# Redistribution of the weight-exactness checks over the Vector engine's program, with a third scratch row for their output

A Trainium2 kernel in raw Bass, reviewed for correctness before it was run.

## The reference

~~~python
import numpy as np
import jax
import jax.numpy as jnp
def _softmax(x, axis=-1):
    return jax.nn.softmax(x, axis=axis)
def _gelu(x):
    return jax.nn.gelu(x, approximate=True)
def _silu(x):
    return jax.nn.silu(x)
def _sigmoid(x):
    return jax.nn.sigmoid(x)
def _layernorm(x, axis=-1, eps=1e-05):
    m = jnp.mean(x, axis=axis, keepdims=True)
    v = jnp.var(x, axis=axis, keepdims=True)
    return (x - m) / jnp.sqrt(v + eps)
def _scatter_add(tgt, idx, src, axis=0):
    return tgt.at[idx].add(src)
def _segment_sum(src, seg, n):
    return jax.ops.segment_sum(src, seg, n)
kernel_name = 'mk_flamingo_gated_d1_seqx_r4_43e1e3'
def setup_inputs(seed: int=0):
    np.random.seed(seed)
    _w = jnp.asarray
    def _rec_inputs():
        import jax
        import jax.numpy as jnp
        _rk = jax.random.key(seed)
        x = -0.000125 + 0.9999 * jax.random.normal(jax.random.fold_in(_rk, 1), (2, 512, 1024), jnp.float32)
        _lenS = 512 - jax.random.randint(jax.random.fold_in(_rk, 7), (2,), 0, max(1, 512 // 4) + 1, jnp.int32)
        _lenS2 = 1024 - jax.random.randint(jax.random.fold_in(_rk, 8), (2,), 0, max(1, 1024 // 4) + 1, jnp.int32)
        _ctx_4096P = jax.random.normal(jax.random.fold_in(_rk, 11), (2, 16, 1024), jnp.float32)
        _ctx_4096c = jax.random.dirichlet(jax.random.fold_in(_rk, 511), 0.3 * jnp.ones((16,), jnp.float32), (2, 1024))
        _ctx_4096t = jnp.einsum('bsk,bkd->bsd', _ctx_4096c, _ctx_4096P)
        _ctx_4096t = _ctx_4096t * jax.lax.rsqrt(jnp.mean(jnp.square(_ctx_4096t)) + 1e-12) * 0.953939
        ctx_4096 = -5.72187e-05 + 0.999849 * (_ctx_4096t + 0.3 * jax.random.normal(jax.random.fold_in(_rk, 611), (2, 1024, 1024), jnp.float32))
        _g = jax.random.normal(jax.random.fold_in(_rk, 9001), (2, 1), jnp.float32)
        _g = jnp.sign(_g) * jnp.maximum(jnp.abs(_g), 1.0) + (_g == 0) * 1.0
        g_xattn = _g[0]
        g_ffn = _g[1]
        return (x, ctx_4096, g_xattn, g_ffn)
    x, ctx_4096, g_xattn, g_ffn = _rec_inputs()
    def _L0_xattn_setup():
        import jax, jax.numpy as jnp
        import numpy as np
        QMIN = 0.0
        QMAX = 255.0
        def fake_quant(x, scale, zp):
            s = scale.reshape(())
            z = zp.reshape(())
            q = jnp.clip(jnp.round(x / s + z), QMIN, QMAX)
            return (q - z) * s
        key = jax.random.key(seed)
        k1, k2 = jax.random.split(key)
        B, M, K, N = (4, 512, 1024, 1024)
        x1 = jax.random.normal(k1, (B, M, K), dtype=jnp.float32)
        x2 = jax.random.normal(k2, (B, K, N), dtype=jnp.float32)
        x1_scale = jnp.full((1,), 8.0 / 255.0, dtype=jnp.float32)
        x1_zp = jnp.full((1,), 128.0, dtype=jnp.float32)
        x2_scale = jnp.full((1,), 8.0 / 255.0, dtype=jnp.float32)
        x2_zp = jnp.full((1,), 128.0, dtype=jnp.float32)
        return {'x1': x1, 'x2': x2, 'x1_scale': x1_scale, 'x1_zp': x1_zp, 'x2_scale': x2_scale, 'x2_zp': x2_zp}
    _L0_xattn_all = _L0_xattn_setup()
    _L0_xattn_in = {k: v for k, v in _L0_xattn_all.items() if k in ('x1_scale', 'x1_zp', 'x2_scale', 'x2_zp')}
    del _L0_xattn_all
    def _L0_ffn_setup():
        import jax, jax.numpy as jnp
        import numpy as np
        def _simulate_fp8_e4m3(w):
            return w.astype(jnp.float8_e4m3fn).astype(jnp.float32)
        key = jax.random.key(seed)
        k_x, k_w, k_s, k_b = jax.random.split(key, 4)
        B, S, D_in, D_out = (4, 512, 1024, 1024)
        x = jax.random.normal(k_x, (B, S, D_in), dtype=jnp.bfloat16)
        w_real = jax.random.normal(k_w, (D_out, D_in), dtype=jnp.float32) * 0.02
        weight_scale = jnp.array([0.001], dtype=jnp.float32)
        weight = _simulate_fp8_e4m3(w_real / weight_scale)
        bias = jax.random.normal(k_b, (D_out,), dtype=jnp.float32) * 0.02
        return {'x': x, 'weight': weight, 'weight_scale': weight_scale, 'bias': bias}
    _L0_ffn_all = _L0_ffn_setup()
    _L0_ffn_in = {k: v for k, v in _L0_ffn_all.items() if k in ('weight', 'weight_scale', 'bias')}
    del _L0_ffn_all
    return {'x': x, 'ctx_4096': ctx_4096, 'g_xattn': g_xattn, 'g_ffn': g_ffn, 'L0_xattn_x1_scale': _L0_xattn_in['x1_scale'], 'L0_xattn_x1_zp': _L0_xattn_in['x1_zp'], 'L0_xattn_x2_scale': _L0_xattn_in['x2_scale'], 'L0_xattn_x2_zp': _L0_xattn_in['x2_zp'], 'L0_ffn_weight': _L0_ffn_in['weight'], 'L0_ffn_weight_scale': _L0_ffn_in['weight_scale'], 'L0_ffn_bias': _L0_ffn_in['bias']}
def reference(x, ctx_4096, g_xattn, g_ffn, L0_xattn_x1_scale, L0_xattn_x1_zp, L0_xattn_x2_scale, L0_xattn_x2_zp, L0_ffn_weight, L0_ffn_weight_scale, L0_ffn_bias):
    import jax
    import jax.numpy as jnp
    def _L0_xattn_ref(x1, x2, x1_scale, x1_zp, x2_scale, x2_zp):
        import jax, jax.numpy as jnp
        import numpy as np
        QMIN = 0.0
        QMAX = 255.0
        def fake_quant(x, scale, zp):
            s = scale.reshape(())
            z = zp.reshape(())
            q = jnp.clip(jnp.round(x / s + z), QMIN, QMAX)
            return (q - z) * s
        q1 = fake_quant(x1, x1_scale, x1_zp)
        q2 = fake_quant(x2, x2_scale, x2_zp)
        return jnp.matmul(q1, q2)
    def _L0_ffn_ref(x, weight, weight_scale, bias):
        import jax, jax.numpy as jnp
        import numpy as np
        def _simulate_fp8_e4m3(w):
            return w.astype(jnp.float8_e4m3fn).astype(jnp.float32)
        out_dtype = x.dtype
        w_deq = (weight * weight_scale).astype(out_dtype)
        out = jnp.einsum('bsi,oi->bso', x, w_deq)
        out = out + bias.astype(out_dtype)
        return out.astype(out_dtype)
    x = x + jnp.tanh(g_xattn[0]) * _L0_xattn_ref(_layernorm(x, axis=-1), ctx_4096, L0_xattn_x1_scale, L0_xattn_x1_zp, L0_xattn_x2_scale, L0_xattn_x2_zp)
    x = x + jnp.tanh(g_ffn[0]) * _L0_ffn_ref(_layernorm(x, axis=-1), L0_ffn_weight, L0_ffn_weight_scale, L0_ffn_bias)
    return x
_drawn_inputs = setup_inputs
def setup_inputs(seed=0):
    import zlib
    import numpy as np
    out = dict(_drawn_inputs(seed))
    spreads = {}
    factors = {'L0_ffn_bias': 64.0}
    for name, (base, spread) in spreads.items():
        noise = np.random.default_rng([zlib.crc32(name.encode()), seed]).standard_normal(out[name].shape)
        drawn = base * np.exp(spread * noise) if base else spread * noise
        out[name] = jnp.asarray(drawn.astype(out[name].dtype))
    for name, factor in factors.items():
        out[name] = (out[name] * factor).astype(out[name].dtype)
    return out
~~~

## The kernel before

This version passed the check below.

~~~python
import concourse.bass as bass
from concourse import mybir
from contextlib import ExitStack
def gated_quant_matmul_ffn_kernel(nc, x, ctx_kv, w_t, bias, params, out):
    fp32, bf16, fp16, u8 = mybir.dt.float32, mybir.dt.bfloat16, mybir.dt.float16, mybir.dt.uint8
    ALU = mybir.AluOpType
    ACT = mybir.ActivationFunctionType
    P = 128
    BATCH, SEQ, D = x.shape
    KT = D // P
    TPB = SEQ // P
    NT = BATCH * TPB
    HB = 512
    NH = D // HB
    KH = KT // NH
    EPS = 1e-5
    RING = 4
    SPLIT = 4
    LOOP = range(2, NT - 2)
    WARM = (26, 30)
    LIFT = 2.0 ** 10
    x_rows = x.rearrange("b (t p) d -> (b t) p d", p=P)
    out_rows = out.rearrange("b (t p) d -> (b t) p d", p=P)
    ctx_rows = ctx_kv.rearrange("b (k p) n -> b k p n", p=P)
    w_rows = w_t.rearrange("(k p) n -> k p n", p=P)
    def half(h):
        return slice(h * HB, (h + 1) * HB)
    def slot(t):
        return bass.ds(t, 1)
    def k_half(rows, h):
        return rows[:, h * KH:(h + 1) * KH, :].rearrange("p k m -> p (k m)")
    stack = ExitStack()
    with stack:
        def sb(name, shape, dt):
            return stack.enter_context(nc.sbuf_tensor(name, shape, dt))
        def pb(name, shape, dt):
            return stack.enter_context(nc.psum_tensor(name, shape, dt))
        def sem(name):
            return stack.enter_context(nc.semaphore(name))
        y = sb("y", [P, NT, D], fp32)
        x_u8 = sb("x_u8", [P, 2, D], u8)
        x_q = sb("x_q", [P, 2, D], bf16)
        norm = sb("norm", [P, D], fp32)
        ctx_raw = sb("ctx_raw", [P, KT, D], fp32)
        ctx_u8 = sb("ctx_u8", [P, RING, D], u8)
        ctx_q = sb("ctx_q", [P, KT, D], bf16)
        w_raw = sb("w_raw", [P, KT, D], fp32)
        w16 = sb("w16", [P, KT, D], fp16)
        aT = sb("aT", [P, NT, KT, P], bf16)
        n_hi = sb("n_hi", [P, NT, KT, P], fp16)
        n_lo = sb("n_lo", [P, NT, KT, P], fp16)
        bias_row = sb("bias_row", [1, D], fp32)
        ones_row = sb("ones_row", [1, P], fp32)
        bias_g = sb("bias_g", [P, D], fp32)
        ident = sb("ident", [P, P], fp32)
        ident_bf = sb("ident_bf", [P, P], bf16)
        par = sb("par", [P, 7], fp32)
        g1, g2, scale1, scale2, zero1, zero2, ws = (par[:, i:i + 1] for i in range(7))
        tanh_g = sb("tanh_g", [P, 2], fp32)
        inv2 = sb("inv2", [P, 1], fp32)
        nzero2 = sb("nzero2", [P, 1], fp32)
        scale1_sq = sb("scale1_sq", [P, 1], fp32)
        scale_product = sb("scale_product", [P, 1], fp32)
        att_unit = sb("att_unit", [P, 1], fp32)
        ffn_unit = sb("ffn_unit", [P, 1], fp32)
        neg_half = sb("neg_half", [P, 1], fp32)
        x_stats = sb("x_stats", [P, NT, NH, 6], fp32)
        x_mv = sb("x_mv", [P, NT, 2], fp32)
        x_var = sb("x_var", [P, NT], fp32)
        x_alpha = sb("x_alpha", [P, NT], fp32)
        x_gamma = sb("x_gamma", [P, NT], fp32)
        y_stats = sb("y_stats", [P, 2, NH, 6], fp32)
        y_mv = sb("y_mv", [P, 2, 2], fp32)
        y_var = sb("y_var", [P, 2], fp32)
        y_alpha = sb("y_alpha", [P, 2], fp32)
        ones_col = sb("ones_col", [P, 1], fp32)
        zeros_u8 = sb("zeros_u8", [P, 2], u8)
        w_differs = sb("w_differs", [P, 2, D], u8)
        inexact = sb("inexact", [P, KT + 2], fp32)
        inexact_sum = sb("inexact_sum", [1, 1], mybir.dt.int32)
        rowsT = sb("rowsT", [P, D], fp32)
        att_bank, ffn_bank, yT_bank = pb("att_bank", [P, D], fp32), pb("ffn_bank", [P, D], fp32), pb("yT_bank", [P, D], fp32)
        xT_bank = pb("xT_bank", [P, 2, D], bf16)
        first_banks = (att_bank, yT_bank, ffn_bank)
        params_in, bias_in = sem("params_in"), sem("bias_in")
        x_in = [sem(f"x_in{i}") for i in range(NT)]
        ctx_in = [sem(f"ctx_in{i}") for i in range(KT)]
        w_in = [sem(f"w_in{i}") for i in range(KT)]
        out_written = sem("out_written")
        pool_const, ident_ready = sem("pool_const"), sem("ident_ready")
        tanh_ready, par_chain, par_ready = sem("tanh_ready"), sem("par_chain"), sem("par_ready")
        bias_spread, bias_ready = sem("bias_spread"), sem("bias_ready")
        x_stats_ready, x_mv_ready, x_coef_ready = sem("x_stats_ready"), sem("x_mv_ready"), sem("x_coef_ready")
        x_u8_ready, x_q_ready, xT_ready, aT_ready = sem("x_u8_ready"), sem("x_q_ready"), sem("xT_ready"), sem("aT_ready")
        ctx_u8_ready, ctx_q_pool, ctx_q_dve = sem("ctx_u8_ready"), sem("ctx_q_pool"), sem("ctx_q_dve")
        w16_pool, w16_act = sem("w16_pool"), sem("w16_act")
        att_done, y_ready, y_stats_ready, y_mv_ready = sem("att_done"), sem("y_ready"), sem("y_stats_ready"), sem("y_mv_ready")
        y_coef_ready, norm_ready, yT_ready = sem("y_coef_ready"), sem("norm_ready"), sem("yT_ready")
        hi_ready, lo_ready, y_bias_ready = sem("hi_ready"), sem("lo_ready"), sem("y_bias_ready")
        ffn_done, out_ready = sem("ffn_done"), sem("out_ready")
        x_var_ready, x_alpha_ready, y_var_ready = sem("x_var_ready"), sem("x_alpha_ready"), sem("y_var_ready")
        zeros_checked, w_checked = sem("zeros_checked"), sem("w_checked")
        inexact_counted, inexact_ready = sem("inexact_counted"), sem("inexact_ready")
        gen_x_in, gen_ctx_in, gen_out_written = sem("gen_x_in"), sem("gen_ctx_in"), sem("gen_out_written")
        gen_ctx_u8_ready, gen_ctx_ready, gen_x_u8_ready = sem("gen_ctx_u8_ready"), sem("gen_ctx_ready"), sem("gen_x_u8_ready")
        gen_norm_ready, gen_normT_ready, gen_rowsT_ready = sem("gen_norm_ready"), sem("gen_normT_ready"), sem("gen_rowsT_ready")
        gen_att_done, gen_y_ready, gen_stats_ready = sem("gen_att_done"), sem("gen_y_ready"), sem("gen_stats_ready")
        gen_mv_ready, gen_var_ready, gen_coef_ready = sem("gen_mv_ready"), sem("gen_var_ready"), sem("gen_coef_ready")
        gen_bias_ready, gen_ffn_done, gen_out_ready = sem("gen_bias_ready"), sem("gen_ffn_done"), sem("gen_out_ready")
        dve_gate, pool_gate = sem("dve_gate"), sem("pool_gate")
        def any_inexact(engine):
            engine.wait_ge(inexact_ready, 1)
            return engine.value_load(inexact_sum[0:1, 0:1]) > 0
        block = stack.enter_context(nc.Block())
        @block.sync
        def _(sp):
            def load_x(t):
                sp.dma_start(y[:, t, :], x_rows[t]).then_inc(x_in[t], 16)
            def load_ctx(b, k):
                if b == 1:
                    sp.wait_ge(ctx_u8_ready, k + 1)
                sp.dma_start(ctx_raw[:, k, :], ctx_rows[b, k]).then_inc(ctx_in[k], 16)
            sp.dma_start(par[:, :], params).then_inc(params_in, 16)
            sp.dma_start(bias_row[:, :], bias).then_inc(bias_in, 16)
            for t in range(3):
                load_x(t)
            for k in range(KT - 2):
                load_ctx(0, k)
            load_x(3)
            for k in range(KT - 2, KT):
                load_ctx(0, k)
            for k in range(KT):
                sp.dma_start(w_raw[:, k, :], w_rows[k]).then_inc(w_in[k], 16)
            load_x(TPB)
            for k in range(KT):
                load_ctx(1, k)
            for t in range(TPB + 1, NT):
                load_x(t)
            with sp.Fori(0, NT) as t:
                for h in range(NH):
                    sp.wait_ge(out_ready, NH * t + h + 1)
                    sp.dma_start(out_rows[t][:, half(h)], y[:, t, half(h)]).then_inc(out_written, 16)
            general = any_inexact(sp)
            sp.wait_ge(out_written, 16 * NT * NH)
            with sp.If(general):
                sp.dma_start(y[:, :, :], x_rows.rearrange("t p d -> p t d")).then_inc(gen_x_in, 16)
                for b in range(BATCH):
                    if b > 0:
                        sp.wait_ge(gen_att_done, TPB * b)
                    sp.dma_start(ctx_raw[:, :, :], ctx_rows[b].rearrange("k p n -> p k n")).then_inc(gen_ctx_in, 16)
                with sp.Fori(0, NT) as t:
                    sp.wait_ge(gen_out_ready, t + 1)
                    sp.dma_start(out_rows[t], y[:, t, :]).then_inc(gen_out_written, 16)
                sp.wait_ge(gen_out_written, 16 * NT)
        @block.gpsimd
        def _(pool):
            nc.gpsimd.memset(neg_half[:, :], -0.5).then_inc(pool_const, 1)
            nc.gpsimd.memset(ones_row[:, :], 1.0).then_inc(pool_const, 1)
            nc.gpsimd.memset(ones_col[:, :], 1.0).then_inc(pool_const, 1)
            nc.gpsimd.memset(ident[:, :], 0.0).then_inc(pool_const, 1)
            pool.wait_ge(pool_const, 4)
            nc.gpsimd.affine_select(out=ident[:, :], in_=ident[:, :], compare_op=ALU.not_equal, fill=1.0, base=0,
                                    pattern=[[-1, P]], channel_multiplier=1).then_inc(pool_const, 1)
            pool.wait_ge(pool_const, 5)
            nc.gpsimd.tensor_copy(ident_bf[:, :], ident[:, :]).then_inc(ident_ready, 1)
            def x_coefficients(t):
                pool.wait_ge(x_mv_ready, t + 1)
                nc.gpsimd.tensor_scalar(x_var[:, t:t + 1], x_mv[:, t, 1:2], EPS, scale1_sq[:, :], ALU.add,
                                        ALU.mult).then_inc(x_var_ready, 1)
                pool.wait_ge(x_var_ready, t + 1)
                nc.gpsimd.tensor_tensor(x_alpha[:, t:t + 1], x_var[:, t:t + 1], neg_half[:, :],
                                        ALU.pow).then_inc(x_alpha_ready, 1)
                pool.wait_ge(x_alpha_ready, t + 1)
                nc.gpsimd.tensor_scalar(x_gamma[:, t:t + 1], x_mv[:, t, 0:1], x_alpha[:, t:t + 1], zero1, ALU.mult,
                                        ALU.subtract).then_inc(x_coef_ready, 1)
            def y_coefficients(t, s):
                pool.wait_ge(y_mv_ready, t + 1)
                pool.sem_inc(pool_gate)
                nc.gpsimd.tensor_scalar(y_var[:, s:s + 1], y_mv[:, s, 1:2], EPS, LIFT ** -2, ALU.add,
                                        ALU.mult).then_inc(y_var_ready, 1)
                pool.wait_ge(y_var_ready, t + 1)
                nc.gpsimd.tensor_tensor(y_alpha[:, s:s + 1], y_var[:, s:s + 1], neg_half[:, :],
                                        ALU.pow).then_inc(y_coef_ready, 1)
            def centre_ctx(b, k):
                pool.wait_ge(ctx_u8_ready, KT * b + k + 1)
                nc.gpsimd.tensor_scalar(ctx_q[:, k, :], ctx_u8[:, k % RING, :], nzero2[:, :], 1.0, ALU.add,
                                        ALU.mult).then_inc(ctx_q_pool, 1)
            def cast_w(k):
                pool.wait_ge(w_in[k], 16)
                nc.gpsimd.tensor_scalar(w16[:, k, :], w_raw[:, k, :], 1.0, 1.0, ALU.mult,
                                        ALU.mult).then_inc(w16_pool, 1)
            def add_bias(t):
                pool.wait_ge(norm_ready, t + 1)
                nc.gpsimd.tensor_tensor(y[:, t, :], y[:, t, :], bias_g[:, :], ALU.add).then_inc(y_bias_ready, 1)
            pool.wait_ge(par_ready, 1)
            for t in range(3):
                x_coefficients(t)
            for k in range(SPLIT):
                centre_ctx(0, k)
            x_coefficients(3)
            for k in range(3):
                cast_w(k)
            y_coefficients(0, 0)
            cast_w(3)
            cast_w(4)
            y_coefficients(1, 1)
            cast_w(5)
            pool.wait_ge(bias_ready, 1)
            add_bias(0)
            pool.wait_ge(att_done, TPB)
            centre_ctx(1, 0)
            y_coefficients(2, 0)
            centre_ctx(1, 1)
            add_bias(1)
            centre_ctx(1, 2)
            centre_ctx(1, 3)
            y_coefficients(3, 1)
            x_coefficients(TPB)
            centre_ctx(1, 4)
            centre_ctx(1, 5)
            centre_ctx(1, 6)
            add_bias(2)
            centre_ctx(1, 7)
            for t in range(TPB + 1, NT):
                x_coefficients(t)
            add_bias(3)
            y_coefficients(TPB, 0)
            with pool.Fori(LOOP.start + 1, LOOP.stop) as t:
                add_bias(t + 1)
                y_coefficients(t + 2, 0)
            add_bias(NT - 1)
            with pool.If(any_inexact(pool)):
                with pool.Fori(0, NT) as t:
                    pool.wait_ge(gen_mv_ready, t + 1)
                    pool.sem_inc(pool_gate)
                    nc.gpsimd.tensor_scalar(y_var[:, 0:1], y_mv[:, 0, 1:2], EPS, LIFT ** -2, ALU.add,
                                            ALU.mult).then_inc(gen_var_ready, 1)
                    pool.wait_ge(gen_var_ready, t + 1)
                    nc.gpsimd.tensor_tensor(y_alpha[:, 0:1], y_var[:, 0:1], neg_half[:, :],
                                            ALU.pow).then_inc(gen_coef_ready, 1)
        @block.scalar
        def _(act):
            act.wait_ge(params_in, 16)
            nc.scalar.activation(tanh_g[:, :], par[:, 0:2], ACT.Tanh).then_inc(tanh_ready, 1)
            act.wait_ge(tanh_ready, 1)
            act.wait_ge(bias_spread, 1)
            nc.scalar.activation(bias_g[:, :], ffn_bank[:, :], ACT.Copy, scale=tanh_g[:, 1:2]).then_inc(bias_ready, 1)
            def quantise_ctx(b, k):
                act.wait_ge(ctx_in[k], 16 * (b + 1))
                if b == 0 and k >= RING:
                    act.wait_ge(ctx_q_pool, k - RING + 1)
                if b == 1 and k < RING:
                    act.wait_ge(ctx_q_dve, k + 1)
                if b == 1 and k >= RING:
                    act.wait_ge(ctx_q_pool, SPLIT + k - RING + 1)
                nc.scalar.activation(ctx_u8[:, k % RING, :], ctx_raw[:, k, :], ACT.Identity, bias=zero2,
                                     scale=inv2[:, :]).then_inc(ctx_u8_ready, 1)
            def cast_w(k):
                act.wait_ge(w_in[k], 16)
                nc.scalar.copy(w16[:, k, :], w_raw[:, k, :]).then_inc(w16_act, 1)
            def keep_xT(t, s):
                act.wait_ge(xT_ready, t + 1)
                nc.scalar.copy(aT[:, t, :, :].rearrange("p k m -> p (k m)"), xT_bank[:, s, :]).then_inc(aT_ready, 1)
            def keep_high(t):
                for h in range(NH):
                    act.wait_ge(yT_ready, NH * t + h + 1)
                    nc.scalar.copy(k_half(n_hi[:, t], h), yT_bank[:, half(h)]).then_inc(hi_ready, 1)
            act.wait_ge(par_ready, 1)
            quantise_ctx(0, 0)
            keep_xT(0, 0)
            quantise_ctx(0, 1)
            keep_xT(1, 1)
            quantise_ctx(0, 2)
            quantise_ctx(0, 3)
            keep_xT(2, 0)
            for k in range(4, KT):
                quantise_ctx(0, k)
            keep_xT(3, 1)
            keep_high(0)
            cast_w(6)
            cast_w(7)
            quantise_ctx(1, 0)
            quantise_ctx(1, 1)
            keep_high(1)
            for k in range(2, 7):
                quantise_ctx(1, k)
            keep_high(2)
            quantise_ctx(1, 7)
            with act.Fori(LOOP.start, LOOP.stop) as t:
                keep_high(t + 1)
                keep_xT(t + 2, 0)
            keep_high(NT - 1)
        @block.vector
        def _(dve):
            dve.wait_ge(params_in, 16)
            nc.vector.reciprocal(inv2[:, :], scale2).then_inc(par_chain, 1)
            nc.vector.tensor_tensor(scale_product[:, :], scale1, scale2, ALU.mult).then_inc(par_chain, 1)
            nc.vector.tensor_tensor(scale1_sq[:, :], scale1, scale1, ALU.mult).then_inc(par_chain, 1)
            nc.vector.tensor_scalar(nzero2[:, :], zero2, -1.0, None, ALU.mult).then_inc(par_chain, 1)
            dve.wait_ge(tanh_ready, 1)
            dve.wait_ge(par_chain, 4)
            nc.vector.tensor_tensor(att_unit[:, :], scale_product[:, :], tanh_g[:, 0:1], ALU.mult).then_inc(par_chain, 1)
            nc.vector.tensor_scalar(ffn_unit[:, :], tanh_g[:, 1:2], ws, 1.0 / LIFT, ALU.mult,
                                    ALU.mult).then_inc(par_ready, 1)
            def x_statistics(t):
                dve.wait_ge(x_in[t], 16)
                for h in range(NH):
                    nc.vector.bn_stats(x_stats[:, t, h, :], y[:, t, half(h)]).then_inc(x_stats_ready, 1)
                dve.wait_ge(x_stats_ready, NH * (t + 1))
                nc.vector.bn_aggr(x_mv[:, t, :], x_stats[:, t, :, :].rearrange("p h s -> p (h s)")).then_inc(x_mv_ready, 1)
            def quantise_x(t, s):
                dve.wait_ge(x_coef_ready, t + 1)
                nc.vector.tensor_scalar(x_u8[:, s, :], y[:, t, :], x_alpha[:, slot(t)], x_gamma[:, slot(t)], ALU.mult,
                                        ALU.subtract).then_inc(x_u8_ready, 1)
            def centre_x(t, s):
                dve.wait_ge(x_u8_ready, t + 1)
                nc.vector.tensor_scalar(x_q[:, s, :], x_u8[:, s, :], zero1, None, ALU.subtract).then_inc(x_q_ready, 1)
            def centre_ctx(k):
                dve.wait_ge(ctx_u8_ready, k + 1)
                nc.vector.tensor_scalar(ctx_q[:, k, :], ctx_u8[:, k % RING, :], zero2, None,
                                        ALU.subtract).then_inc(ctx_q_dve, 1)
            def add_attention(t, bank, halves=range(NH)):
                dve.wait_ge(att_done, t + 1)
                for h in halves:
                    nc.vector.scalar_tensor_tensor(out=y[:, t, half(h)], in0=bank[:, half(h)], scalar=att_unit[:, :],
                                                   in1=y[:, t, half(h)], op0=ALU.mult, op1=ALU.add).then_inc(y_ready, 1)
            def y_statistics(t, s):
                for h in range(NH):
                    dve.wait_ge(y_ready, NH * t + h + 1)
                    dve.sem_inc(dve_gate)
                    nc.vector.bn_stats(y_stats[:, s, h, :], y[:, t, half(h)]).then_inc(y_stats_ready, 1)
                dve.wait_ge(y_stats_ready, NH * t + NH)
                dve.sem_inc(dve_gate)
                nc.vector.bn_aggr(y_mv[:, s, :], y_stats[:, s, :, :].rearrange("p h s -> p (h s)")).then_inc(y_mv_ready, 1)
            def normalise(t, s, first=False):
                dve.wait_ge(y_coef_ready, t + 1)
                if not first:
                    dve.wait_ge(yT_ready, NH * t)
                nc.vector.tensor_scalar(norm[:, :], y[:, t, :], y_mv[:, s, 0:1], y_alpha[:, s:s + 1], ALU.subtract,
                                        ALU.mult).then_inc(norm_ready, 1)
            def keep_low(t):
                for h in range(NH):
                    dve.wait_ge(hi_ready, NH * t + h + 1)
                    nc.vector.tensor_tensor(k_half(n_lo[:, t], h), yT_bank[:, half(h)], k_half(n_hi[:, t], h),
                                            ALU.subtract).then_inc(lo_ready, 1)
            def add_ffn(t, h):
                dve.wait_ge(y_bias_ready, t + 1)
                dve.wait_ge(ffn_done, NH * t + h + 1)
                nc.vector.scalar_tensor_tensor(out=y[:, t, half(h)], in0=ffn_bank[:, half(h)], scalar=ffn_unit[:, :],
                                               in1=y[:, t, half(h)], op0=ALU.mult, op1=ALU.add).then_inc(out_ready, 1)
            def check_zeros():
                zeros = par[:, 4:6]
                nc.vector.tensor_scalar(zeros_u8[:, :], zeros, 1.0, None, ALU.mult).then_inc(zeros_checked, 1)
                dve.wait_ge(zeros_checked, 1)
                nc.vector.tensor_tensor(inexact[:, KT:KT + 2], zeros_u8[:, :], zeros, ALU.not_equal).then_inc(zeros_checked, 1)
            def check_w(k, s):
                nc.vector.scalar_tensor_tensor(out=w_differs[:, s, :], in0=w16[:, k, :], scalar=1.0, in1=w_raw[:, k, :],
                                               op0=ALU.mult, op1=ALU.not_equal,
                                               accum_out=inexact[:, slot(k)]).then_inc(w_checked, 1)
            x_statistics(0)
            x_statistics(1)
            quantise_x(0, 0)
            centre_x(0, 0)
            x_statistics(2)
            quantise_x(1, 1)
            centre_x(1, 1)
            quantise_x(2, 0)
            dve.wait_ge(xT_ready, 1)
            centre_x(2, 0)
            x_statistics(3)
            centre_ctx(4)
            centre_ctx(5)
            centre_ctx(6)
            quantise_x(3, 1)
            centre_ctx(7)
            dve.wait_ge(xT_ready, 2)
            centre_x(3, 1)
            add_attention(0, first_banks[0])
            y_statistics(0, 0)
            add_attention(1, first_banks[1], (0,))
            normalise(0, 0, first=True)
            add_attention(1, first_banks[1], (1,))
            add_attention(2, first_banks[2])
            keep_low(0)
            y_statistics(1, 1)
            add_attention(3, att_bank)
            normalise(1, 1)
            y_statistics(2, 0)
            x_statistics(TPB)
            add_ffn(0, 0)
            keep_low(1)
            add_ffn(0, 1)
            normalise(2, 0)
            y_statistics(3, 1)
            add_ffn(1, 0)
            keep_low(2)
            add_ffn(1, 1)
            quantise_x(TPB, 0)
            centre_x(TPB, 0)
            normalise(3, 1)
            for t in range(TPB + 1, NT):
                x_statistics(t)
            add_ffn(2, 0)
            keep_low(3)
            add_ffn(2, 1)
            check_zeros()
            dve.wait_ge(w16_pool, 6)
            dve.wait_ge(w16_act, 2)
            with dve.Fori(LOOP.start + 1, LOOP.stop) as t:
                check_w(2 * (t - LOOP.start - 1), 0)
                quantise_x(t + 2, 0)
                centre_x(t + 2, 0)
                add_attention(t + 1, att_bank)
                y_statistics(t + 1, 0)
                normalise(t + 1, 0)
                check_w(2 * (t - LOOP.start - 1) + 1, 1)
                add_ffn(t, 0)
                keep_low(t + 1)
                add_ffn(t, 1)
            add_attention(NT - 1, att_bank)
            y_statistics(NT - 1, 0)
            normalise(NT - 1, 0)
            add_ffn(NT - 2, 0)
            keep_low(NT - 1)
            add_ffn(NT - 2, 1)
            for k in range(2 * (len(LOOP) - 1), KT):
                check_w(k, k % 2)
            add_ffn(NT - 1, 0)
            dve.wait_ge(inexact_counted, 1)
            with nc.allow_low_precision(reason="counts are whole numbers"):
                nc.vector.tensor_reduce(inexact_sum[:, :], att_bank[0:1, 0:KT + 2], mybir.AxisListType.X,
                                        ALU.add).then_inc(inexact_ready, 1)
            add_ffn(NT - 1, 1)
            def gen_keep_rows(step):
                dve.wait_ge(gen_normT_ready, step)
                nc.vector.tensor_scalar(rowsT[:, :], yT_bank[:, :], 1.0, None, ALU.mult).then_inc(gen_rowsT_ready, 1)
            with dve.If(any_inexact(dve)):
                dve.wait_ge(gen_x_in, 16)
                with dve.Fori(0, BATCH) as b:
                    dve.wait_ge(gen_ctx_in, 16 * b + 16)
                    for k in range(KT):
                        nc.vector.tensor_scalar(ctx_u8[:, k % RING, :], ctx_raw[:, k, :], inv2[:, :], zero2, ALU.mult,
                                                ALU.add).then_inc(gen_ctx_u8_ready, 1)
                        dve.wait_ge(gen_ctx_u8_ready, KT * b + k + 1)
                        nc.vector.tensor_scalar(ctx_raw[:, k, :], ctx_u8[:, k % RING, :], zero2, None,
                                                ALU.subtract).then_inc(gen_ctx_ready, 1)
                    with dve.Fori(0, TPB) as i:
                        t = TPB * b + i
                        nc.vector.tensor_scalar(x_u8[:, 0, :], y[:, t, :], x_alpha[:, slot(t)], x_gamma[:, slot(t)],
                                                ALU.mult, ALU.subtract).then_inc(gen_x_u8_ready, 1)
                        dve.wait_ge(gen_x_u8_ready, t + 1)
                        nc.vector.tensor_scalar(norm[:, :], x_u8[:, 0, :], zero1, None,
                                                ALU.subtract).then_inc(gen_norm_ready, 1)
                        gen_keep_rows(2 * t + 1)
                        dve.wait_ge(gen_att_done, t + 1)
                        nc.vector.scalar_tensor_tensor(out=y[:, t, :], in0=att_bank[:, :], scalar=att_unit[:, :],
                                                       in1=y[:, t, :], op0=ALU.mult, op1=ALU.add).then_inc(gen_y_ready, 1)
                        dve.wait_ge(gen_y_ready, t + 1)
                        dve.sem_inc(dve_gate)
                        for h in range(NH):
                            nc.vector.bn_stats(y_stats[:, 0, h, :], y[:, t, half(h)]).then_inc(gen_stats_ready, 1)
                        dve.wait_ge(gen_stats_ready, NH * t + NH)
                        dve.sem_inc(dve_gate)
                        nc.vector.bn_aggr(y_mv[:, 0, :],
                                          y_stats[:, 0, :, :].rearrange("p h s -> p (h s)")).then_inc(gen_mv_ready, 1)
                        dve.wait_ge(gen_coef_ready, t + 1)
                        nc.vector.tensor_scalar(norm[:, :], y[:, t, :], y_mv[:, 0, 0:1], y_alpha[:, 0:1], ALU.subtract,
                                                ALU.mult).then_inc(gen_norm_ready, 1)
                        gen_keep_rows(2 * t + 2)
                        nc.vector.tensor_tensor(y[:, t, :], y[:, t, :], bias_g[:, :], ALU.add).then_inc(gen_bias_ready, 1)
                        dve.wait_ge(gen_bias_ready, t + 1)
                        dve.wait_ge(gen_ffn_done, t + 1)
                        nc.vector.scalar_tensor_tensor(out=y[:, t, :], in0=ffn_bank[:, :], scalar=ffn_unit[:, :],
                                                       in1=y[:, t, :], op0=ALU.mult, op1=ALU.add).then_inc(gen_out_ready, 1)
        @block.tensor
        def _(pe):
            def transpose_x(t, s):
                pe.wait_ge(x_q_ready, t + 1)
                for k in range(KT):
                    cols = slice(k * P, (k + 1) * P)
                    last = nc.tensor.transpose(xT_bank[:, s, cols], x_q[:, s, cols], ident_bf[:, :])
                last.then_inc(xT_ready, 1)
            def transpose_y(t, first=False):
                pe.wait_ge(norm_ready, t + 1)
                for h in range(NH):
                    if first:
                        pe.wait_ge(y_ready, NH * 1 + h + 1)
                    else:
                        pe.wait_ge(lo_ready, NH * (t - 1) + h + 1)
                    for k in range(h * KH, (h + 1) * KH):
                        cols = slice(k * P, (k + 1) * P)
                        last = nc.tensor.transpose(yT_bank[:, cols], norm[:, cols], ident[:, :])
                    last.then_inc(yT_ready, 1)
            def attention_step(bank, t, k):
                for h in range(NH):
                    last = nc.tensor.matmul(bank[:, half(h)], aT[:, t, k, :], ctx_q[:, k, half(h)],
                                            start=(k == 0), stop=(k == KT - 1))
                return last
            def first_attention(tiles, k):
                for t in tiles:
                    last = attention_step(first_banks[t], t, k)
                    if k == KT - 1:
                        last.then_inc(att_done, 1)
            def attention(t, evicted):
                pe.wait_ge(aT_ready, t + 1)
                pe.wait_ge(y_ready, NH * evicted)
                for k in range(KT):
                    last = attention_step(att_bank, t, k)
                last.then_inc(att_done, 1)
            def ffn_step(t, h, k):
                nc.tensor.matmul(ffn_bank[:, half(h)], n_hi[:, t, k, :], w16[:, k, half(h)], start=(k == 0), stop=False)
                return nc.tensor.matmul(ffn_bank[:, half(h)], n_lo[:, t, k, :], w16[:, k, half(h)], start=False,
                                        stop=(k == KT - 1))
            def first_ffn():
                pe.wait_ge(y_ready, NH * 3)
                for k in range(6):
                    pe.wait_ge(lo_ready, k // KH + 1)
                    pe.wait_ge(w16_pool, k + 1)
                    for h in range(NH):
                        ffn_step(0, h, k)
                pe.wait_ge(w16_act, 2)
                for h in range(NH):
                    for k in range(6, KT):
                        last = ffn_step(0, h, k)
                    last.then_inc(ffn_done, 1)
                    if h == 0:
                        transpose_y(1)
            def ffn(t, between):
                for h in range(NH):
                    pe.wait_ge(out_ready, NH * (t - 1) + h + 1)
                    for k in range(KT):
                        if h == 0 and k % KH == 0:
                            pe.wait_ge(lo_ready, NH * t + k // KH + 1)
                        if h == NH - 1 and k == KH:
                            between()
                        last = ffn_step(t, h, k)
                    last.then_inc(ffn_done, 1)
            pe.wait_ge(ident_ready, 1)
            pe.wait_ge(bias_in, 16)
            for h in range(NH):
                last = nc.tensor.matmul(ffn_bank[:, half(h)], ones_row[:, :], bias_row[:, half(h)], start=True, stop=True)
            last.then_inc(bias_spread, 1)
            def keep_warm(n):
                for _ in range(n):
                    nc.tensor.transpose(xT_bank[:, 1, 0:P], ident_bf[:, :], ident_bf[:, :])
            keep_warm(WARM[0])
            transpose_x(0, 0)
            keep_warm(WARM[1])
            transpose_x(1, 1)
            pe.wait_ge(aT_ready, 1)
            transpose_x(2, 0)
            pe.wait_ge(aT_ready, 2)
            for k in range(3):
                pe.wait_ge(ctx_q_pool, k + 1)
                first_attention((0, 1), k)
            pe.wait_ge(aT_ready, 3)
            pe.wait_ge(bias_ready, 1)
            for k in range(3):
                first_attention((2,), k)
            pe.wait_ge(ctx_q_pool, 4)
            first_attention((0, 1, 2), 3)
            pe.wait_ge(ctx_q_dve, 1)
            first_attention((0, 1, 2), 4)
            pe.wait_ge(ctx_q_dve, 2)
            first_attention((0, 1, 2), 5)
            pe.wait_ge(ctx_q_dve, 3)
            first_attention((0, 1), 6)
            transpose_x(3, 1)
            pe.wait_ge(ctx_q_dve, 4)
            first_attention((0, 1), 7)
            first_attention((2,), 6)
            first_attention((2,), 7)
            attention(3, 1)
            transpose_y(0, first=True)
            first_ffn()
            ffn(1, lambda: transpose_y(2))
            def between(t):
                transpose_y(t + 1)
                pe.wait_ge(aT_ready, t + 2)
                transpose_x(t + 2, 0)
            with pe.Fori(LOOP.start, LOOP.stop) as t:
                ffn(t, lambda: between(t))
                pe.wait_ge(ctx_q_pool, SPLIT + KT)
                attention(t + 2, t + 2)
            ffn(NT - 2, lambda: transpose_y(NT - 1))
            def count_inexact():
                pe.wait_ge(zeros_checked, 2)
                pe.wait_ge(w_checked, KT)
                pe.wait_ge(y_ready, NH * NT)
                nc.tensor.matmul(att_bank[0:1, 0:KT + 2], ones_col[:, :], inexact[:, :], start=True,
                                 stop=True).then_inc(inexact_counted, 1)
            ffn(NT - 1, count_inexact)
            def gen_transpose(step):
                pe.wait_ge(gen_norm_ready, step)
                for k in range(KT):
                    cols = slice(k * P, (k + 1) * P)
                    last = nc.tensor.transpose(yT_bank[:, cols], norm[:, cols], ident[:, :])
                last.then_inc(gen_normT_ready, 1)
            def gen_product(bank, right, step):
                pe.wait_ge(gen_rowsT_ready, step)
                for h in range(NH):
                    for k in range(KT):
                        last = nc.tensor.matmul(bank[:, half(h)], rowsT[:, k * P:(k + 1) * P], right[:, k, half(h)],
                                                start=(k == 0), stop=(k == KT - 1))
                return last
            with pe.If(any_inexact(pe)):
                with pe.Fori(0, BATCH) as b:
                    with pe.Fori(0, TPB) as i:
                        t = TPB * b + i
                        gen_transpose(2 * t + 1)
                        pe.wait_ge(gen_ctx_ready, KT * b + KT)
                        gen_product(att_bank, ctx_raw, 2 * t + 1).then_inc(gen_att_done, 1)
                        gen_transpose(2 * t + 2)
                        gen_product(ffn_bank, w_raw, 2 * t + 2).then_inc(gen_ffn_done, 1)
def kernel(x, ctx_4096, g_xattn, g_ffn, L0_xattn_x1_scale, L0_xattn_x1_zp, L0_xattn_x2_scale, L0_xattn_x2_zp,
           L0_ffn_weight, L0_ffn_weight_scale, L0_ffn_bias):
    import numpy as np
    import concourse.bacc as bacc
    from concourse.bass_utils import run_bass_kernel_spmd
    params = np.concatenate([np.asarray(a).reshape(1) for a in (
        g_xattn, g_ffn, L0_xattn_x1_scale, L0_xattn_x2_scale, L0_xattn_x1_zp, L0_xattn_x2_zp, L0_ffn_weight_scale)])
    arrays = {
        "x": np.ascontiguousarray(x),
        "ctx_kv": np.ascontiguousarray(ctx_4096),
        "w_t": np.ascontiguousarray(np.asarray(L0_ffn_weight).T),
        "bias": np.ascontiguousarray(np.asarray(L0_ffn_bias).reshape(1, -1)),
        "params": np.ascontiguousarray(np.broadcast_to(params, (128, params.shape[0]))),
    }
    nc = bacc.Bacc("TRN2", target_bir_lowering=False, num_devices=1)
    args = [nc.dram_tensor(n, a.shape, mybir.dt.from_np(a.dtype), kind="ExternalInput").ap() for n, a in arrays.items()]
    out = nc.dram_tensor("out", arrays["x"].shape, mybir.dt.float32, kind="ExternalOutput").ap()
    gated_quant_matmul_ffn_kernel(nc, *args, out)
    r = run_bass_kernel_spmd(nc, [arrays], core_ids=[0])
    return r.results[0]["out"]
~~~

## The change

The kernel proves at run time that the fp16 copy of the weights equals the fp32 original, one `check_w` per 128-row block, and takes a general path if any block differs. The change lightens the steady loop on the Vector engine from two checks per trip to one. The zero-point check and blocks 0 and 1 move ahead of the loop into the first batch's tail, blocks 2 to 4 stay in the loop, and blocks 5, 6 and 7 follow it. `w_differs` gains a third row so that the closing checks need not reuse a row written shortly before.

~~~diff
--- before.py
+++ after.py
@@ -74,9 +74,9 @@
         y_var = sb("y_var", [P, 2], fp32)
         y_alpha = sb("y_alpha", [P, 2], fp32)
         ones_col = sb("ones_col", [P, 1], fp32)
         zeros_u8 = sb("zeros_u8", [P, 2], u8)
-        w_differs = sb("w_differs", [P, 2, D], u8)
+        w_differs = sb("w_differs", [P, 3, D], u8)
         inexact = sb("inexact", [P, KT + 2], fp32)
         inexact_sum = sb("inexact_sum", [1, 1], mybir.dt.int32)
         rowsT = sb("rowsT", [P, D], fp32)
         att_bank, ffn_bank, yT_bank = pb("att_bank", [P, D], fp32), pb("ffn_bank", [P, D], fp32), pb("yT_bank", [P, D], fp32)
@@ -392,8 +392,13 @@
             add_ffn(0, 1)
             normalise(2, 0)
             y_statistics(3, 1)
             add_ffn(1, 0)
+            check_zeros()
+            dve.wait_ge(w16_pool, 6)
+            dve.wait_ge(w16_act, 2)
+            for k in range(LOOP.start):
+                check_w(k, k)
             keep_low(2)
             add_ffn(1, 1)
             quantise_x(TPB, 0)
             centre_x(TPB, 0)
@@ -402,30 +407,27 @@
                 x_statistics(t)
             add_ffn(2, 0)
             keep_low(3)
             add_ffn(2, 1)
-            check_zeros()
-            dve.wait_ge(w16_pool, 6)
-            dve.wait_ge(w16_act, 2)
             with dve.Fori(LOOP.start + 1, LOOP.stop) as t:
-                check_w(2 * (t - LOOP.start - 1), 0)
                 quantise_x(t + 2, 0)
                 centre_x(t + 2, 0)
                 add_attention(t + 1, att_bank)
                 y_statistics(t + 1, 0)
                 normalise(t + 1, 0)
-                check_w(2 * (t - LOOP.start - 1) + 1, 1)
+                check_w(t - 1, 1)
                 add_ffn(t, 0)
                 keep_low(t + 1)
                 add_ffn(t, 1)
             add_attention(NT - 1, att_bank)
             y_statistics(NT - 1, 0)
             normalise(NT - 1, 0)
+            check_w(LOOP.stop - 1, 1)
             add_ffn(NT - 2, 0)
             keep_low(NT - 1)
             add_ffn(NT - 2, 1)
-            for k in range(2 * (len(LOOP) - 1), KT):
-                check_w(k, k % 2)
+            check_w(KT - 2, 0)
+            check_w(KT - 1, 2)
             add_ffn(NT - 1, 0)
             dve.wait_ge(inexact_counted, 1)
             with nc.allow_low_precision(reason="counts are whole numbers"):
                 nc.vector.tensor_reduce(inexact_sum[:, :], att_bank[0:1, 0:KT + 2], mybir.AxisListType.X,
~~~

## The check

The check is the build for the chip, then a run in the instruction-level simulator with its race detector on. The run must end, and the outputs must be finite and agree with the reference within bounds. The ways it can end:

A. it passes
B. a data race: two accesses to the same memory (SBUF, PSUM or DRAM) that nothing orders, a PSUM bank conflict among them
C. a semaphore race: a wait that different increments can meet, or an increment or clear that is not ordered with a wait and can change what the wait sees
D. deadlock or hang: instructions wait on each other for ever, whether the build finds the cycle, the simulator stops, or the run times out
E. NaN or inf turns up in an output or on the way
F. wrong values: finite, but they differ from the reference by more than the check allows
G. a read of memory that was never written or still holds another tile's data, or an access out of bounds
H. the build refuses the kernel: no space, an operand or instruction that the hardware rules do not allow, or a check of the builder such as low-precision accumulation
I. the chip stops the program with an error

## The review, before the run

Constants: KT = 8, NT = 8, TPB = 4, NH = 2, `LOOP` = 2..5. The Vector loop runs t = 3, 4, 5.

**Coverage of `inexact`.** `for k in range(LOOP.start)` gives blocks 0 and 1. `check_w(t - 1, 1)` gives 2, 3, 4. `check_w(LOOP.stop - 1, 1)` gives 5, and the last two calls give 6 and 7. Each column 0..7 is written once, and `check_zeros` writes columns 8 and 9. The matmul in `count_inexact` reads no unwritten column.

**Counts.** `w_checked` gets 2 + 3 + 1 + 2 = 8 increments, matching `pe.wait_ge(w_checked, KT)`. `zeros_checked` reaches 2. All increments of both come from the Vector engine, so neither wait can be met by a foreign increment.

**Deadlock at the earlier waits.** `dve.wait_ge(w16_pool, 6)` and `dve.wait_ge(w16_act, 2)` now follow `add_ffn(1, 0)`. That call already waited for `ffn_done` >= 3, which lies behind `first_ffn`. `first_ffn` itself waits for `w16_pool` up to 6 and `w16_act` 2, so the moved waits are already met. Of the Vector engine's signals, the latest that Pool's `cast_w(5)` needs is `y_mv_ready` 2, produced earlier on the Vector engine.

At the end, PE reaches `count_inexact` in half 1 of `ffn(7)`, after `out_ready` 14 from `add_ffn(6, 1)`. Checks 6 and 7 follow that call directly with no wait, so `w_checked` reaches 8. `add_ffn(7, 0)` needs `ffn_done` 15, from half 0, and `y_bias_ready` 8, from Pool's `add_bias(7)`. There is no cycle.

**Reads of `w_raw` and `w16`.** Each cast waits for `w_in[k]` and then increments `w16_pool` or `w16_act`. The two Vector waits therefore order both the loads and the casts before the first check. Only the general path reuses `w_raw`, as a read.

**Reuse of `w_differs`.** Same-engine order alone should not be trusted, so each reuse needs an observed later completion.
- Row 0: block 0, then block 6, with the whole loop between.
- Row 1: block 1, then 2. The `x_stats_ready` waits of `x_statistics(5..7)` lie between.
- Row 1: 2, 3, 4, 5. Each next write follows a `y_statistics` whose waits on `y_ready` and `y_stats_ready` are met by Vector instructions issued after the previous check.
- Row 1 for block 7 would have been doubtful: nothing between `check_w(5, 1)` and it observes block 5's completion. Row 2 avoids this.

**Ordering lost by moving `check_zeros`.** Its wait used to sit just before the loop. The first trip's `quantise_x(5, 0)` overwrites `x_u8` row 0, last read by `centre_x(4, 0)`. The waits in `x_statistics(5..7)` and then `x_coef_ready` 6 still order that. `centre_x(5, 0)` overwrites `x_q` row 0; `ffn_done` 6 in `add_ffn(2, 1)` covers `transpose_x(4, 0)`. `norm` is held by `yT_ready` 8, and `y_stats`/`y_mv` row 0 were drained long before. In later trips, `x_u8` reuse is covered by the preceding `y_statistics` and `ffn_done`. Apart from PE's wait for the `w_checked` total, nothing waited on the removed in-loop check.

**Space.** This deserves the least trust. The large tensors, including 3072 bytes of `w_differs` and 4096 of `rowsT`, sum to 211200 bytes per partition. The small ones at 32-byte padding add 1184, giving 212384. The Trainium skill's SBUF page puts the usable size at about 208 KiB, which leaves a few hundred bytes. A fourth row would not fit, and 64-byte padding would consume everything. PSUM is unchanged at eight banks.

**Shapes and numerics.** `t - 1` spans 2..4, inside KT, and uses the same kind of index expression as before. `slot(k)` with an integer was already used. Back-to-back checks with distinct rows and accumulator columns existed before. The output arithmetic is unchanged, and the fp8-valued weights should be exact in fp16, so the general branch stays untaken.

Chances: A 0.89, B 0.04, C 0.01, D 0.01, E 0.005, F 0.01, G 0.005, H 0.025, I 0.005.

Forecast: A

## The result

The version passed the check.

## An earlier try

An earlier version of this change failed with a data race:

~~~text
RaceCondition: Single-core race (core 0)
WRITE(w_differs) without proper synchronization with prior op WRITE(w_differs) which is DVE instruction #132, but this WRITE is only synchronized with DVE instructions through #131.
Prior Instruction I-783 : DVE TensorScalarPtr out=[dt.uint8@w_differs_set+1024:[[2048, 128], [1, 1024]], dt.float32@inexact_set+5:[[10, 128], [1, 1]]] in=[dt.float16@w16_set+5120:[[8192, 128], [1, 1024]], 1, dt.float32@w_raw_set+5120:[[8192, 128], [1, 1024]]] op0=AluOpType.mult reverse0=False op1=AluOpType.not_equal reverse1=False apply_transpose=False is_tensor_scalar_addr=False is_scalar_tensor_tensor=True is_tensor_tensor_scan=False negate_second_output=False  update:S[w_checked]++1
[cut]
~~~

From that version to this one:

~~~diff
--- before.py
+++ after.py
@@ -75,7 +75,7 @@
         y_alpha = sb("y_alpha", [P, 2], fp32)
         ones_col = sb("ones_col", [P, 1], fp32)
         zeros_u8 = sb("zeros_u8", [P, 2], u8)
-        w_differs = sb("w_differs", [P, 2, D], u8)
+        w_differs = sb("w_differs", [P, 3, D], u8)
         inexact = sb("inexact", [P, KT + 2], fp32)
         inexact_sum = sb("inexact_sum", [1, 1], mybir.dt.int32)
         rowsT = sb("rowsT", [P, D], fp32)
@@ -426,7 +426,7 @@
             keep_low(NT - 1)
             add_ffn(NT - 2, 1)
             check_w(KT - 2, 0)
-            check_w(KT - 1, 1)
+            check_w(KT - 1, 2)
             add_ffn(NT - 1, 0)
             dve.wait_ge(inexact_counted, 1)
             with nc.allow_low_precision(reason="counts are whole numbers"):
~~~

## Which parts matter

Each of these was run through the same check:

- the change without its part at lines 78 to 78 (from `w_differs = sb("w_differs", [P, 2, D], u8)`) of the kernel before: was refused by the build ("IndexError: index 2 for dimension 1 is out of range [0, 2) for [128, 2, 1024]. Note bass does not support negative indexing. /   line 634, in kernel: gated_quant_matmul_ffn_kernel(nc, *args, out) /   line 293, in gated_quant_matmul_ffn_kernel: @block.vector")
- the change without its part at lines 396 to 396 (from `keep_low(2)`) of the kernel before: deadlocked ("DeadlockException: Deadlock detected! / simulate(): machine quiescent with 6 timeline(s) still parked — deadlock: /   core 0 I-1500: parked on SemWait { wait: SyncWait { sync_type: semaphore, id: 161, ant_name: Some("zeros_checked"), wait_mode: sem_ge_imm, wait_value: Some(2), wait_reg: None }, receive_overhead_ns: 12 }")
- the change without its part at lines 406 to 410 (from `check_zeros()`) of the kernel before: failed with a data race ("RaceCondition: Single-core race (core 0) / READ(zeros_u8) without proper synchronization with prior op WRITE(zeros_u8) which is DVE instruction #87, but this READ is only synchronized with DVE instructions through #81. / Prior Instruction I-649 : DVE TensorScalarPtr out=[dt.uint8@zeros_u8_set:[[2, 128], [1, 2]]] in=[dt.float32@par_set+4:[[7, 128], [1, 2]], 1] op0=AluOpType.mult reverse0=False op1=AluOpType.bypass reverse1=False apply_transpose=False is_tensor_scalar_addr=False is_scalar_tensor_tensor=False is_tensor_tensor_scan=False negate_second_output")

## Why

**Row reuse of `w_differs`.** This is the place that decides. In the earlier try the last call was `check_w(KT - 1, 1)`, so row 1 was written by block 5 and then again by block 7. The race report names the prior write as `w_differs_set+1024` with `inexact_set+5` and `w16_set+5120`. That is row 1, block 5, so it is `check_w(LOOP.stop - 1, 1)`, DVE instruction #132. The second write was ordered only with DVE instructions through #131.

The code explains that boundary. `normalise(NT - 1, 0)` stands directly before the block 5 check. `keep_low(NT - 1)` waits on `hi_ready`, which follows `yT_ready`, which follows `norm_ready` 8. So the Vector engine learns that the normalisation has finished. The waits on `y_bias_ready` and `ffn_done` in `add_ffn(NT - 2, ...)` rest on no later Vector instruction, because half 1 of `ffn(NT - 2)` asks for `out_ready` 12 and, through `transpose_y(NT - 1)`, for `norm_ready` 8 and `lo_ready` 14, and none of these is raised after `normalise(NT - 1, 0)`. Four other Vector calls, `check_w(KT - 2, 0)` among them, stand between the two checks, yet none proves that the first check has ended. `check_w(KT - 1, 2)` writes a row that nothing else writes, and the race is gone.

Nothing reads `w_differs`; only `accum_out` is used. The race detector still refuses two unordered writes to scratch.

**The other reuses of the rows.**
- Row 1, block 1 then 2: `centre_x(TPB, 0)` waits on `x_u8_ready` 5, raised by a `quantise_x` issued after the block 1 check.
- Row 1, blocks 2 to 3 and 3 to 4: `quantise_x(t + 2, 0)` and the wait in `centre_x` come between them on the next trip.
- Row 1, block 4 to 5: `y_statistics(NT - 1, 0)` waits on `y_ready`, raised by `add_attention(NT - 1, att_bank)`, which comes after the block 4 check.
- Row 0, block 0 then 6: the whole loop lies between.

**The third row must exist.** With the shape left at `[P, 2, D]`, the build stopped with "index 2 for dimension 1 is out of range [0, 2)". The larger tensor does fit, since the full change was built.

**`check_zeros` must run exactly once.** Without the inserted part, the call is gone altogether, and so are the checks of blocks 0 and 1, so `w_checked` would stop at 6 as well. On PE, half 0 of `ffn(NT - 1, count_inexact)` completes. Half 1 then reaches `pe.wait_ge(zeros_checked, 2)`, the only wait for that value, and no instruction raises the semaphore. On the Vector engine, `add_ffn(NT - 1, 0)` comes before `dve.wait_ge(inexact_counted, 1)`, whose increment stands after PE's wait. PE therefore waits for nobody and the Vector engine waits for PE. The run deadlocked on `zeros_checked`.

If the old place is kept as well, the call runs twice. (That run also kept the old first check in the loop, which comes after the reported read.) The helper's `dve.wait_ge(zeros_checked, 1)` is an absolute threshold that the first call has already met. In the second call it orders nothing, and the read of `zeros_u8` raced with the write just before it.

**Counts.** The check increments are 2 + 3 + 1 + 2 = 8, which matches `pe.wait_ge(w_checked, KT)`. The blocks are 0–1, 2–4, 5, 6, 7, so each column of `inexact` is written once. The moved waits on `w16_pool` 6 and `w16_act` 2 come after `add_ffn(1, 0)`. Its `ffn_done` 3 lies behind `first_ffn`, which had waited for the same values.

**Not settled.** No run isolates the other row reuses or the x-side buffers next to the removed waits; those rest on the code. No run shows an inexact weight, so nothing shown says whether the moved checks would still select the general path. A gain in speed is not run.

## On a chip

The pass says nothing of speed: the Trainium skill's page "SBUF — State Buffer" says a Vector instruction with two SBUF inputs contends with a GpSimd instruction that reads SBUF, and each `check_w` has two such inputs, so its new place may cost or save time. Whether the earlier try's overlapping writes would have done harm on a chip is also open; the code never reads `w_differs`, and nothing shown tests it.

## The review in hindsight

The forecast was right, and the deciding step is in the review: "nothing between `check_w(5, 1)` and it observes block 5's completion. Row 2 avoids this." The earlier try's report confirms exactly that pair, with block 5 in row 1 as the unordered prior write. The review reached it by asking, for each reuse, which later wait observes the earlier check, instead of trusting the order of the Vector program.

Its count of `w_checked` to 8 and `zeros_checked` to 2 also held. The deadlock with the inserted part left out shows how much the `zeros_checked` count mattered.

One weakness is the ranking. It says that space "deserves the least trust", although its own figures leave a few hundred bytes and its own chance for a data race (0.04) is higher than that for a build refusal (0.025). The runs show the row index as the sensitive spot. The review also did not point out that `check_zeros` waits on an absolute threshold and would race if called twice.

## What to carry to other kernels

When checks or other scratch-writing calls are moved within one engine's program, list every reuse of each scratch row. Off TensorE, name the wait between the two writes that observes the completion of the first write, or of a later engine instruction of the same compute engine, or an explicit drain of that engine; an increment by the sequencer alone, such as `dve.sem_inc(dve_gate)`, or a later DMA's completion does not by itself show it. Instructions in between are not enough, and a row that nobody reads still counts for the race detector. For a helper that raises a semaphore and then waits on a fixed value of it, check how often it is called and which other waits count on its increments: here zero calls of `check_zeros` left a waiter parked, and a second call made its own wait empty.
